# A change to a kernel

A Trainium2 kernel in Tile. Each change is traced through the code before it is run; then its result is given, and at the end why.

## The inputs

From the reference program:

~~~python
kernel_name = 'mk_cond_resid_d2_seqx_r4_52c477'
_drawn_inputs = setup_inputs
def setup_inputs(seed: int=0):
    np.random.seed(seed)
    _w = jnp.asarray
    def _rec_inputs():
        import jax
        import jax.numpy as jnp
        _rk = jax.random.key(seed)
        x = -0.000125 + 0.9999 * jax.random.normal(jax.random.fold_in(_rk, 1), (8, 256, 1024), jnp.float32)
        _lenS = 256 - jax.random.randint(jax.random.fold_in(_rk, 7), (8,), 0, max(1, 256 // 4) + 1, jnp.int32)
        _lenS2 = 256 - jax.random.randint(jax.random.fold_in(_rk, 8), (8,), 0, max(1, 256 // 4) + 1, jnp.int32)
        itok_B_0_7 = jax.random.randint(jax.random.fold_in(_rk, 11), (8,), 0, 8, jnp.int32)
        itok_B_0_15 = jax.random.randint(jax.random.fold_in(_rk, 12), (8,), 0, 16, jnp.int32)
        return (x, itok_B_0_7, itok_B_0_15)
    x, itok_B_0_7, itok_B_0_15 = _rec_inputs()
    def _L0_cond_setup():
        import jax, jax.numpy as jnp
        import numpy as np
        TOP_K = 2
        LANG_BIAS = 5.0
        SCALING = 32.0 / 16.0
        LANGUAGE_PAD_ID = -1
        key = jax.random.key(seed)
        ks = jax.random.split(key, 6)
        B, T, D, O, E, R = (4, 512, 1024, 1024, 8, 16)
        x = jax.random.normal(ks[0], (B, T, D), dtype=jnp.float32)
        language_ids = jax.random.randint(ks[1], (B,), 0, E).astype(jnp.int64)
        W = jax.random.normal(ks[2], (O, D), dtype=jnp.float32) * (1.0 / np.sqrt(D))
        Wr = jax.random.normal(ks[3], (E, D), dtype=jnp.float32) * (1.0 / np.sqrt(D))
        A = jax.random.normal(ks[4], (E, R, D), dtype=jnp.float32) * (1.0 / np.sqrt(D))
        Bm = jax.random.normal(ks[5], (O, R), dtype=jnp.float32) * 0.0
        Bm = jnp.broadcast_to(Bm, (E, O, R)) + jax.random.normal(ks[5], (E, O, R), dtype=jnp.float32) * 0.02
        return {'x': x, 'language_ids': language_ids, 'W': W, 'Wr': Wr, 'A': A, 'B': Bm}
    _L0_cond_all = _L0_cond_setup()
    _L0_cond_in = {k: v for k, v in _L0_cond_all.items() if k in ('W', 'Wr', 'A', 'B')}
    del _L0_cond_all
    def _L1_cond_setup():
        import jax, jax.numpy as jnp
        import numpy as np
        MAX_LORAS = 16
        IN, OUT = (1024, 1024)
        B, S = (8, 512)
        key = jax.random.key(seed)
        k1, k2, k3 = jax.random.split(key, 3)
        x = jax.random.normal(k1, (B, S, IN), dtype=jnp.float32)
        adapter_ids = jax.random.randint(k2, (B,), 0, MAX_LORAS)
        weight = jax.random.normal(k3, (MAX_LORAS, OUT, IN), dtype=jnp.float32) * 0.02
        return {'x': x, 'adapter_ids': adapter_ids, 'weight': weight}
    _L1_cond_all = _L1_cond_setup()
    _L1_cond_in = {k: v for k, v in _L1_cond_all.items() if k in ('weight',)}
    del _L1_cond_all
    return {'x': x, 'itok_B_0_7': itok_B_0_7, 'itok_B_0_15': itok_B_0_15, 'L0_cond_W': _L0_cond_in['W'], 'L0_cond_Wr': _L0_cond_in['Wr'], 'L0_cond_A': _L0_cond_in['A'], 'L0_cond_B': _L0_cond_in['B'], 'L1_cond_weight': _L1_cond_in['weight']}
def setup_inputs(seed=0):
    import zlib
    import numpy as np
    out = dict(_drawn_inputs(seed))
    spreads = {}
    factors = {'L0_cond_Wr': 4.977}
    for name, (base, spread) in spreads.items():
        noise = np.random.default_rng([zlib.crc32(name.encode()), seed]).standard_normal(out[name].shape)
        drawn = base * np.exp(spread * noise) if base else spread * noise
        out[name] = jnp.asarray(drawn.astype(out[name].dtype))
    for name, factor in factors.items():
        out[name] = (out[name] * factor).astype(out[name].dtype)
    return out
~~~

## The kernel

This version passes the check below.

~~~python
from contextlib import ExitStack
import concourse.bass as bass
import concourse.tile as tile
from concourse import mybir
from concourse.bass import ts
from concourse.masks import make_identity
from concourse._compat import with_exitstack
F32 = mybir.dt.float32
I32 = mybir.dt.int32
AF = mybir.ActivationFunctionType
ALU = mybir.AluOpType
AX = mybir.AxisListType
PSUM = bass.MemoryType.PSUM
P = 128
NE = 8
LANG_BIAS = 5.0
SCALING = 2.0
NEG = -3.0e38
@with_exitstack
def kernel_body(
    ctx: ExitStack,
    tc: tile.TileContext,
    xT: bass.AP,
    lang: bass.AP,
    adapt: bass.AP,
    wT: bass.AP,
    wrT: bass.AP,
    aT: bass.AP,
    bT: bass.AP,
    w1: bass.AP,
    out: bass.AP,
):
    nc = tc.nc
    D = O = 1024
    ER = aT.shape[2]
    E = NE
    R = ER // E
    NB = lang.shape[1]
    NAD = w1.shape[0]
    S = 256
    KC = D // P
    KH = KC // 2
    TB = 512
    NH = 2
    TH = 2 * TB
    Q = TB // 2
    C = TH // P
    G = 4
    EP = P // G
    KG = KC // G
    SH = S // 2
    OG = O // 2
    GH = OG // 2
    NGRP = NB * 2
    const = ctx.enter_context(tc.tile_pool(name="const", bufs=1))
    slots_p = ctx.enter_context(tc.tile_pool(name="slots", bufs=1))
    sub = ctx.enter_context(tc.tile_pool(name="sub", bufs=2))
    upool = ctx.enter_context(tc.tile_pool(name="upool", bufs=1))
    zpool = ctx.enter_context(tc.tile_pool(name="zpool", bufs=4))
    rpool = ctx.enter_context(tc.tile_pool(name="rpool", bufs=1))
    ps_acc = ctx.enter_context(tc.tile_pool(name="ps_acc", bufs=6, space=PSUM))
    ps_r = ctx.enter_context(tc.tile_pool(name="ps_r", bufs=1, space=PSUM))
    slot = [slots_p.tile([P, KH, TB], F32, name=f"slot{i}") for i in range(17)]
    wslot = [
        {"11": 0, "12": 1, "21": 2, "22": 3, "s1": 4},
        {"11": 4, "12": 1, "21": 0, "22": 2, "s1": 3},
    ]
    xslot = [{"11": 9, "12": 10, "21": 11, "22": 12}, {"11": 5, "12": 6, "21": 7, "22": 8}]
    yslot = [{"11": 13, "12": 14, "21": 15, "22": 16}, {"11": 9, "12": 10, "21": 11, "22": 12}]
    u3slot = [12, 8]
    rawslot = [(3, 1), (4, 0), (2, 7)]
    tslot = [[(6, 0), (6, 1), (5, 0)], [(5, 1), (8, 0), (8, 1)]]
    def wblk(h, ij):
        return slot[wslot[h][ij]]
    def xblk(h, ij):
        return slot[xslot[h][ij]]
    def quarter(blk, i, j):
        return blk[:, 2 * i : 2 * i + 2, j * Q : (j + 1) * Q]
    def yq(h, ij):
        return slot[yslot[h][ij]].rearrange("p k (c n) -> p k c n", c=2).rearrange(
            "p k c n -> p (k c) n"
        ).rearrange("p (q m) n -> p q m n", q=4)
    a_sb = const.tile([P, KC, ER], F32, name="a_sb")
    wr_sb = const.tile([P, KC, EP], F32, name="wr_sb")
    b_sb = const.tile([ER, O], F32, name="b_sb")
    ids = const.tile([P, 2, NB], I32, name="ids")
    def load_xk(h, i, j, k):
        nc.sync.dma_start(xblk(h, f"{i+1}{j+1}")[:, k, :], xT[h, i, j, :, k, :])
    def load_x(h, i, j):
        nc.sync.dma_start(xblk(h, f"{i+1}{j+1}"), xT[h, i, j])
    def load_w(h, i, j):
        nc.sync.dma_start(wblk(h, f"{i+1}{j+1}"), wT[i, j])
    for i in range(2):
        for k in range(KH):
            nc.scalar.dma_start(a_sb[:, i * KH + k, :], aT[:, i * KH + k, :])
            load_xk(0, i, 0, k)
    nc.scalar.dma_start(wr_sb, wrT)
    nc.scalar.dma_start(ids[:, 0, :], lang.partition_broadcast(P))
    nc.scalar.dma_start(ids[:, 1, :], adapt.partition_broadcast(P))
    load_w(0, 0, 0)
    load_x(0, 0, 1)
    load_x(0, 1, 1)
    load_w(0, 0, 1)
    nc.scalar.dma_start(b_sb, bT)
    load_w(0, 1, 0)
    load_w(0, 1, 1)
    ident = const.tile([P, P], F32, name="ident")
    make_identity(nc, ident)
    desc_i = const.tile([P, E], I32, name="desc_i")
    nc.gpsimd.iota(desc_i, pattern=[[-1, E]], base=E, channel_multiplier=0)
    ecol_i = const.tile([P, E], I32, name="ecol_i")
    nc.gpsimd.iota(ecol_i, pattern=[[1, E]], base=0, channel_multiplier=0)
    desc = const.tile([P, E], F32, name="desc")
    nc.vector.tensor_copy(desc, desc_i)
    ecol = const.tile([P, E], F32, name="ecol")
    nc.vector.tensor_copy(ecol, ecol_i)
    sel = const.tile([P, E], F32, name="sel")
    nc.vector.tensor_tensor(sel, ident[:, :E], ident[:, EP : EP + E], ALU.add)
    for g in range(2, G):
        nc.vector.tensor_tensor(sel, sel, ident[:, g * EP : g * EP + E], ALU.add)
    ids_f = const.tile([P, 2, NB], F32, name="ids_f")
    bias = const.tile([P, NB, E], F32, name="bias")
    aid_i = const.tile([P, NB], I32, name="aid_i")
    def use_ids():
        nc.vector.tensor_copy(ids_f, ids)
        nc.vector.tensor_tensor(
            bias,
            ids_f[:, 0, :].unsqueeze(2).to_broadcast([P, NB, E]),
            ecol.unsqueeze(1).to_broadcast([P, NB, E]),
            ALU.is_equal,
        )
        nc.vector.tensor_scalar(bias, bias, LANG_BIAS, None, ALU.mult)
        wrap = const.tile([P, NB], F32, name="wrap")
        nc.vector.tensor_scalar(wrap, ids_f[:, 1, :], 0.0, float(NAD), ALU.is_lt, ALU.mult)
        nc.vector.tensor_tensor(wrap, ids_f[:, 1, :], wrap, ALU.add)
        nc.vector.tensor_scalar(aid_i, wrap, 0.0, float(NAD - 1), ALU.max, ALU.min)
    def tt(out_, x, y, op):
        nc.vector.tensor_tensor(out_, x, y, op)
    def add(out_, x, y):
        tt(out_, x, y, ALU.add)
    def minus(out_, x, y):
        tt(out_, x, y, ALU.subtract)
    def add_identity(blk, start=0):
        d = blk
        d = bass.AP(d.tensor, d.offset, [d.ap[0], [TB + P, KH], [1, P]])
        add(d, d, ident.unsqueeze(1).to_broadcast([P, KH, P]))
    hT, lgT, gate8, hg = {}, {}, {}, {}
    ps_t = {}
    def project(h, j):
        ps_h = ps_r.tile([ER, TB], F32, name=f"ps_h_{h}_{j}", tag="r1")
        for k in range(KC):
            nc.tensor.matmul(
                ps_h,
                lhsT=a_sb[:, k, :],
                rhs=xblk(h, f"{k // KH + 1}{j+1}")[:, k % KH, :],
                start=(k == 0),
                stop=(k == KC - 1),
            )
        hT[h, j] = rpool.tile([ER, TB], F32, name=f"hT_{h}_{j}", tag=f"hT{j}")
        nc.scalar.copy(hT[h, j], ps_h)
    def route(h, j):
        ps_l = ps_r.tile([P, TB], F32, name=f"ps_l_{h}_{j}", tag="r2")
        for i in range(KG):
            for g in range(G):
                k = i * G + g
                nc.tensor.matmul(
                    ps_l[ts(g, EP), :],
                    lhsT=wr_sb[:, k, :],
                    rhs=xblk(h, f"{k // KH + 1}{j+1}")[:, k % KH, :],
                    start=(i == 0),
                    stop=(i == KG - 1),
                )
        lgT[h, j] = rpool.tile([P, TB], F32, name=f"lgT_{h}_{j}", tag=f"lgT{j}")
        nc.scalar.copy(lgT[h, j], ps_l)
    def logits(h):
        ps = ps_r.tile([P, C, E], F32, name=f"ps_t_{h}", tag="r2")
        for c in range(C):
            j, r = divmod(c, TB // P)
            nc.tensor.matmul(
                ps[:, c, :], lhsT=lgT[h, j][:, ts(r, P)], rhs=sel, start=True, stop=True
            )
        lg = rpool.tile([P, C, E], F32, name=f"lg_{h}", tag="lg")
        nbh, per = NB // NH, S // P
        add(
            lg.rearrange("p (b c) e -> p b c e", b=nbh),
            ps.rearrange("p (b c) e -> p b c e", b=nbh),
            bias[:, h * nbh : (h + 1) * nbh, :].unsqueeze(2).to_broadcast([P, nbh, per, E]),
        )
        gate8[h] = lg
    def first_max(src, h, n):
        m = rpool.tile([P, C], F32, name=f"m{n}_{h}", tag=f"m{n}")
        place = rpool.tile([P, C, E], F32, name=f"place{n}_{h}", tag=f"place{n}")
        first = rpool.tile([P, C], F32, name=f"first{n}_{h}", tag=f"first{n}")
        hot = rpool.tile([P, C, E], F32, name=f"hot{n}_{h}", tag=f"hot{n}")
        wide = [P, C, E]
        return m, hot, [
            lambda: nc.vector.tensor_reduce(m, src, AX.X, ALU.max),
            lambda: tt(place, src, m.unsqueeze(2).to_broadcast(wide), ALU.is_equal),
            lambda: tt(place, place, desc.unsqueeze(1).to_broadcast(wide), ALU.mult),
            lambda: nc.vector.tensor_reduce(first, place, AX.X, ALU.max),
            lambda: tt(hot, place, first.unsqueeze(2).to_broadcast(wide), ALU.is_equal),
        ]
    def gating(h):
        lg = gate8[h]
        m1, hot1, ops1 = first_max(lg, h, 1)
        rest = rpool.tile([P, C, E], F32, name=f"rest_{h}", tag="rest")
        m2, hot2, ops2 = first_max(rest, h, 2)
        dm = rpool.tile([P, C], F32, name=f"dm_{h}", tag="dm")
        ex = rpool.tile([P, C], F32, name=f"ex_{h}", tag="ex")
        den = rpool.tile([P, C], F32, name=f"den_{h}", tag="den")
        g1 = rpool.tile([P, C], F32, name=f"g1_{h}", tag="g1")
        g2 = rpool.tile([P, C], F32, name=f"g2_{h}", tag="g2")
        wide = [P, C, E]
        gate8[h] = hot1
        return ops1 + [
            lambda: nc.vector.scalar_tensor_tensor(rest, hot1, NEG, lg, ALU.mult, ALU.add)
        ] + ops2 + [
            lambda: minus(dm, m2, m1),
            lambda: nc.scalar.activation(ex, dm, AF.Exp),
            lambda: nc.vector.tensor_scalar(den, ex, 1.0, None, ALU.add),
            lambda: nc.vector.reciprocal(g1, den),
            lambda: nc.vector.tensor_scalar(g1, g1, SCALING, None, ALU.mult),
            lambda: tt(g2, g1, ex, ALU.mult),
            lambda: tt(hot1, hot1, g1.unsqueeze(2).to_broadcast(wide), ALU.mult),
            lambda: tt(hot2, hot2, g2.unsqueeze(2).to_broadcast(wide), ALU.mult),
            lambda: add(hot1, hot1, hot2),
        ]
    def apply_gates(h):
        hg[h] = rpool.tile([ER, TH], F32, name=f"hg_{h}", tag="hg")
        n = C // 2
        for j in range(2):
            gates = rpool.tile([P, n * E, R], F32, name=f"gates_{h}_{j}", tag=f"lgT{j}")
            nc.vector.tensor_copy(
                gates,
                gate8[h][:, j * n : (j + 1) * n, :]
                .rearrange("p c e -> p (c e)")
                .unsqueeze(2)
                .to_broadcast([P, n * E, R]),
            )
            ps_g = ps_r.tile([ER, TB], F32, name=f"ps_g_{h}_{j}", tag=f"r{j+1}")
            flat = gates.rearrange("p ce r -> p (ce r)")
            for c in range(n):
                nc.tensor.transpose(ps_g[:, ts(c, P)], flat[:, ts(c, ER)], ident)
            tt(hg[h][:, ts(j, TB)], ps_g, hT[h, j], ALU.mult)
    bdiff = const.tile([ER, OG + 3 * Q], F32, name="bdiff")
    def b_differences():
        minus(bdiff[:, :OG], b_sb[:, :OG], b_sb[:, OG:])
        for n, x in enumerate((b_sb[:, :OG], b_sb[:, OG:], bdiff[:, :OG])):
            minus(bdiff[:, OG + n * Q : OG + (n + 1) * Q], x[:, :Q], x[:, Q:])
    def b_part(rows):
        x = (b_sb[:, :OG], b_sb[:, OG:], bdiff[:, :OG])[rows]
        return x[:, :Q], x[:, Q:], bdiff[:, OG + rows * Q : OG + (rows + 1) * Q]
    todo = []
    def pump(n=1):
        for _ in range(n):
            if todo:
                todo.pop(0)()
    def flush():
        pump(len(todo))
    def halves(fn, out_, x, y):
        return [
            lambda c=c: fn(out_[:, 2 * c : 2 * c + 2, :], x[:, 2 * c : 2 * c + 2, :], y[:, 2 * c : 2 * c + 2, :])
            for c in range(2)
        ]
    subs = {}
    def make_subs(key, wb, xb):
        a = lambda i, j: quarter(wb, j, i)
        b = lambda i, j: quarter(xb, i, j)
        t = {}
        def op(name, fn, x, y):
            def run():
                bufs = 2 if name in ("s1", "s2", "t1", "t2") else 1
                t[name] = sub.tile([P, 2, Q], F32, name=f"{name}_{key}", tag=name, bufs=bufs)
                fn(t[name], *(t[v] if isinstance(v, str) else v for v in (x, y)))
            return run
        subs[key] = (a, b, t)
        return [
            op("s1", add, a(1, 0), a(1, 1)),
            op("s2", minus, "s1", a(0, 0)),
            op("t1", minus, b(0, 1), b(0, 0)),
            op("t2", minus, b(1, 1), "t1"),
            op("s3", minus, a(0, 0), a(1, 0)),
            op("t3", minus, b(1, 1), b(0, 1)),
            op("t4", minus, b(1, 0), "t2"),
            op("s4", minus, a(0, 1), "s2"),
        ]
    def product(key, base, dest, lora=None, tokens=None):
        a, b, t = subs.pop(key)
        bank = {}
        if lora is not None:
            up0, up1, up_d = b_part(lora)
            tok = lambda c: tokens[:, c * Q : (c + 1) * Q]
        def mm(name, lhs, rhs, first=False, up=None, c=0):
            if first:
                bank[name] = ps_acc.tile([P, 2, Q], F32, name=f"{name}_{key}", tag="acc")
            for k in range(2):
                for m in range(2):
                    nc.tensor.matmul(
                        bank[name][:, m, :],
                        lhsT=lhs[:, k, ts(m, P)],
                        rhs=rhs[:, k, :],
                        start=(first and k == 0 and m == 0),
                        stop=(k == 1),
                        skip_group_check=True,
                    )
            if up is not None and lora is not None:
                for m in range(2):
                    nc.tensor.matmul(
                        bank[name][:, m, :],
                        lhsT=up[:, ts(m, P)],
                        rhs=tok(c),
                        start=False,
                        stop=True,
                        skip_group_check=True,
                    )
            return bank[name]
        if lora is None:
            up0 = up1 = up_d = None
        u2 = upool.tile([P, 2, Q], F32, name=f"u2_{key}", tag="u2")
        u3 = upool.tile([P, 2, Q], F32, name=f"u3_{key}", tag="u3")
        A = mm("A", a(0, 0), b(0, 0), True)
        p1 = upool.tile([P, 3, 2, Q], F32, name=f"p1_{key}", tag="p1")
        if base is None:
            nc.scalar.copy(p1[:, 0], A)
            pump()
            p12 = p21 = p22 = p1[:, 0]
        else:
            add(p1, A.unsqueeze(1).to_broadcast([P, 3, 2, Q]), base[:, 1:4])
            p12, p21, p22 = p1[:, 0], p1[:, 1], p1[:, 2]
        B = mm("B", t["s2"], t["t2"], True)
        add(u2, B, p12)
        pump()
        A = mm("A", a(0, 1), b(1, 0), False, up0, 0)
        if base is None:
            nc.scalar.copy(dest[:, 0], A)
            pump()
        else:
            add(dest[:, 0], A, base[:, 0])
        pump()
        B = mm("B", t["s3"], t["t3"])
        add(u3, B, p22)
        pump()
        Cb = mm("C", t["s1"], t["t1"], True, up1, 1)
        add(dest[:, 3], Cb, u3)
        pump()
        B = mm("B", a(1, 1), t["t4"], False, up1, 0)
        add(dest[:, 2], B, p21)
        pump()
        Cb = mm("C", t["s4"], b(1, 1), False, up_d, 1)
        add(dest[:, 1], Cb, u2)
        flush()
    raws, tws, sums = {}, {}, {}
    def load_w1(n):
        b, g = divmod(n, 2)
        raws[n] = [slot[i] for i in rawslot[n % 3]]
        v = nc.sync.value_load(aid_i[0:1, b : b + 1], min_val=0, max_val=NAD - 1)
        for i in range(2):
            nc.sync.dma_start(raws[n][i], w1[bass.ds(v, 1), g, i].rearrange("a p k n -> p (a k) n"))
    def block(n, i, j):
        return raws[n][i][:, :, j * GH : (j + 1) * GH]
    def prep_w1(n):
        g = n % 2
        tws[n] = [slot[i].rearrange("p k (u n) -> p (k u) n", u=2)[:, 4 * v : 4 * v + 4, :] for i, v in tslot[g]]
        return [
            lambda: add_identity(raws[n][g]),
            lambda: minus(tws[n][0], block(n, 1, 1), block(n, 0, 1)),
            lambda: minus(block(n, 0, 1), block(n, 0, 1), block(n, 0, 0)),
            lambda: minus(tws[n][1], block(n, 1, 1), block(n, 0, 1)),
            lambda: minus(tws[n][2], block(n, 1, 0), tws[n][1]),
        ]
    def yhalf(b):
        h, r = divmod(b, NB // NH)
        j, c = divmod(r, 2)
        def half(i, k):
            blk = yq(h, f"{k+1}{j+1}")
            v = blk.rearrange("p (r c) m n -> p r c m n", c=2)[:, :, c]
            return v[:, :, :, i * SH : (i + 1) * SH]
        return half
    def prep_y(b):
        half = yhalf(b)
        def tile_of(i):
            t = sub.tile([P, 2, 2, SH], F32, name=f"sy{i}_{b}", tag=("s1", "s2", "t1", "t2")[i], bufs=2)
            sums[b].append(t)
            return t
        def s1():
            sums[b] = []
            add(tile_of(0), half(1, 0), half(1, 1))
        return [
            s1,
            lambda: minus(tile_of(1), sums[b][0], half(0, 0)),
            lambda: minus(tile_of(2), half(0, 0), half(1, 0)),
            lambda: minus(tile_of(3), half(0, 1), sums[b][1]),
        ]
    def adapter_group(n):
        b, g = divmod(n, 2)
        half = yhalf(b)
        s1, s2, s3, s4 = sums[b]
        t3, t2, t4n = tws.pop(n)
        t1 = block(n, 0, 1)
        bank = {}
        def mm(name, lhs, rhs, first=False):
            if first:
                bank[name] = ps_acc.tile([P, TB], F32, name=f"{name}1_{n}", tag="acc")
            for k in range(KH):
                nc.tensor.matmul(
                    bank[name][:, :GH],
                    lhsT=lhs[:, k // 2, k % 2, :],
                    rhs=rhs[:, k, :],
                    start=(first and k == 0),
                    stop=(k == KH - 1),
                    skip_group_check=True,
                )
            return bank[name][:, :GH]
        z = [zpool.tile([P, OG], F32, name=f"z_{n}_{i}", tag="z") for i in range(2)]
        p1 = upool.tile([P, GH], F32, name=f"q1_{n}", tag="p1")
        u2 = upool.tile([P, GH], F32, name=f"q2_{n}", tag="u2")
        u3 = upool.tile([P, GH], F32, name=f"q3_{n}", tag="u3")
        nc.scalar.copy(p1, mm("A", half(0, 0), block(n, 0, 0), True))
        pump()
        add(u2, mm("B", s2, t2, True), p1)
        pump()
        nc.scalar.copy(z[0][:, :GH], mm("A", half(0, 1), block(n, 1, 0)))
        pump()
        add(u3, mm("B", s3, t3), p1)
        pump()
        add(z[1][:, GH:], mm("C", s1, t1, True), u3)
        pump()
        add(z[1][:, :GH], mm("B", half(1, 1), t4n), p1)
        pump()
        add(z[0][:, GH:], mm("C", s4, block(n, 1, 1)), u2)
        flush()
        for i in (1, 0):
            r = b * S + i * SH
            nc.sync.dma_start(out[r : r + SH, ts(g, OG)], z[i])
        if n + 3 < NGRP:
            load_w1(n + 3)
    ctx.enter_context(tc.manual_schedule())
    w0 = lambda ij: wblk(0, ij)
    add_identity(w0("11"))
    for f in make_subs("0_1", w0("11"), xblk(0, "11")):
        f()
    use_ids()
    b_differences()
    add_identity(w0("22"))
    project(0, 0)
    route(0, 0)
    project(0, 1)
    route(0, 1)
    for h in range(NH):
        W = lambda ij, h=h: wblk(h, ij)
        X = lambda ij, h=h: xblk(h, ij)
        y11, y12, y21, y22 = (yq(h, ij) for ij in ("11", "12", "21", "22"))
        u3 = slot[u3slot[h]].rearrange("p k (c n) -> p (k c) n", c=2).rearrange(
            "p (q m) n -> p q m n", q=4
        )
        if h == 0:
            logits(0)
            todo += gating(0)
        todo += make_subs(f"{h}_2", W("12"), X("21"))
        todo += halves(add, W("s1"), W("21"), W("22"))
        product(f"{h}_1", None, y21)
        if h == 0:
            apply_gates(0)
            for i in range(2):
                for j in range(2):
                    load_x(1, i, j)
        todo += halves(minus, X("12"), X("12"), X("11"))
        todo += halves(minus, W("11"), W("s1"), W("11"))
        todo += make_subs(f"{h}_5", W("s1"), X("12"))
        tok = hg[h][:, :TB], hg[h][:, TB:]
        product(f"{h}_2", y21, y11, 0, tok[0])
        todo += halves(minus, W("12"), W("12"), W("11"))
        todo += make_subs(f"{h}_3", W("12"), X("22"))
        product(f"{h}_5", None, y22, 1, tok[1])
        if h == 0:
            load_w(1, 0, 0)
        todo += halves(minus, X("12"), X("22"), X("12"))
        todo += halves(minus, X("11"), X("12"), X("11"))
        todo += make_subs(f"{h}_6", W("11"), X("12"))
        product(f"{h}_3", None, y12, 2, tok[1])
        if h == 0:
            load_w(1, 0, 1)
            project(1, 0)
            route(1, 0)
        else:
            load_w1(0)
        todo += halves(minus, X("21"), X("21"), X("12"))
        todo += halves(minus, W("21"), W("22"), W("11"))
        todo += make_subs(f"{h}_7", W("21"), X("11"))
        y12b, y21b, y22b = (slot[yslot[h][ij]] for ij in ("12", "21", "22"))
        todo += halves(add, y12b, y12b, y22b)
        product(f"{h}_6", y21, y21)
        if h == 0:
            load_w(1, 1, 0)
            project(1, 1)
            route(1, 1)
        todo += make_subs(f"{h}_4", W("22"), X("21"))
        todo += halves(add, y12b, y12b, y21b)
        product(f"{h}_7", y21, u3)
        todo += halves(add, y22b, y22b, slot[u3slot[h]])
        if h == 0:
            load_w(1, 1, 1)
            todo += [lambda: add_identity(wblk(1, "11"))]
            todo += make_subs("1_1", wblk(1, "11"), xblk(1, "11"))
            logits(1)
            todo += gating(1)
        else:
            load_w1(1)
            todo += prep_w1(0)
            todo += prep_y(0)
        product(f"{h}_4", u3, y21, 1, tok[0])
        if h == 0:
            apply_gates(1)
            add_identity(wblk(1, "22"))
        else:
            load_w1(2)
    for n in range(NGRP):
        if n + 1 < NGRP:
            todo += prep_w1(n + 1)
        if n % 2 and n + 1 < NGRP:
            todo += prep_y((n + 1) // 2)
        adapter_group(n)
def kernel(
    x,
    itok_B_0_7,
    itok_B_0_15,
    L0_cond_W,
    L0_cond_Wr,
    L0_cond_A,
    L0_cond_B,
    L1_cond_weight,
):
    import numpy as np
    import concourse.bacc as bacc
    from concourse.bass_utils import run_bass_kernel_spmd
    x, W, Wr, A, Bm, W1 = (
        np.asarray(v) for v in (x, L0_cond_W, L0_cond_Wr, L0_cond_A, L0_cond_B, L1_cond_weight)
    )
    NB, S, D = x.shape
    O = W.shape[0]
    E, R, _ = A.shape
    def k_major(m):
        return m.T.reshape(D // P, P, m.shape[0]).transpose(1, 0, 2)
    arrays = {
        "xT": x.reshape(2, 2, 512, 2, 4, P).transpose(0, 3, 1, 5, 4, 2),
        "lang": np.asarray(itok_B_0_7).reshape(1, NB),
        "adapt": np.asarray(itok_B_0_15).reshape(1, NB),
        "wT": W.reshape(2, 512, 2, 4, P).transpose(0, 2, 4, 3, 1),
        "wrT": np.concatenate([k_major(Wr), np.zeros((P, D // P, P // 4 - E), Wr.dtype)], 2),
        "aT": k_major(A.reshape(E * R, D)),
        "bT": Bm.transpose(0, 2, 1).reshape(E * R, O),
        "w1": W1.reshape(-1, 2, O // 2, 2, 4, P).transpose(0, 1, 3, 5, 4, 2),
    }
    arrays = {f"{n}_dram": np.ascontiguousarray(a) for n, a in arrays.items()}
    nc = bacc.Bacc("TRN2", target_bir_lowering=False, num_devices=1)
    args = [
        nc.dram_tensor(n, a.shape, mybir.dt.from_np(a.dtype), kind="ExternalInput").ap()
        for n, a in arrays.items()
    ]
    args.append(nc.dram_tensor("out_dram", (NB * S, O), F32, kind="ExternalOutput").ap())
    with tile.TileContext(nc) as tc:
        kernel_body(tc, *args)
    r = run_bass_kernel_spmd(nc, [arrays], core_ids=[0])
    return r.results[0]["out_dram"].reshape(NB, S, O)
~~~

## The check

Each version is built for the chip and then run in the instruction-level simulator with its race detector on. The run must end, and the outputs must be finite and agree with the reference within bounds. A version can fail by a data race, a semaphore race, a deadlock, NaN or inf, wrong values, a read of memory that it has not written, or a refusal by the build. The simulator fills memory that was never written with NaN and refuses most reads of bytes that still belong to an earlier tile. Tile gives a tile its slot at its first write; tiles of one tag take their slots in the order in which the code first writes them, while other ready work may be reordered; a deadlock over slots is found when the kernel is built.

## Change 1, to the kernel above

~~~diff
--- before.py
+++ after.py
@@ -251,12 +251,11 @@
         x = (b_sb[:, :OG], b_sb[:, OG:], bdiff[:, :OG])[rows]
         return x[:, :Q], x[:, Q:], bdiff[:, OG + rows * Q : OG + (rows + 1) * Q]
     todo = []
-    def pump(n=1):
-        for _ in range(n):
-            if todo:
-                todo.pop(0)()
+    def pump(left):
+        for _ in range(-(-len(todo) // (left + 1))):
+            todo.pop(0)()
     def flush():
-        pump(len(todo))
+        pump(0)
     def halves(fn, out_, x, y):
         return [
             lambda c=c: fn(out_[:, 2 * c : 2 * c + 2, :], x[:, 2 * c : 2 * c + 2, :], y[:, 2 * c : 2 * c + 2, :])
@@ -322,30 +321,29 @@
         p1 = upool.tile([P, 3, 2, Q], F32, name=f"p1_{key}", tag="p1")
         if base is None:
             nc.scalar.copy(p1[:, 0], A)
-            pump()
+            pump(6)
             p12 = p21 = p22 = p1[:, 0]
         else:
             add(p1, A.unsqueeze(1).to_broadcast([P, 3, 2, Q]), base[:, 1:4])
             p12, p21, p22 = p1[:, 0], p1[:, 1], p1[:, 2]
         B = mm("B", t["s2"], t["t2"], True)
         add(u2, B, p12)
-        pump()
+        pump(5)
         A = mm("A", a(0, 1), b(1, 0), False, up0, 0)
         if base is None:
             nc.scalar.copy(dest[:, 0], A)
-            pump()
         else:
             add(dest[:, 0], A, base[:, 0])
-        pump()
+        pump(4)
         B = mm("B", t["s3"], t["t3"])
         add(u3, B, p22)
-        pump()
+        pump(3)
         Cb = mm("C", t["s1"], t["t1"], True, up1, 1)
         add(dest[:, 3], Cb, u3)
-        pump()
+        pump(2)
         B = mm("B", a(1, 1), t["t4"], False, up1, 0)
         add(dest[:, 2], B, p21)
-        pump()
+        pump(1)
         Cb = mm("C", t["s4"], b(1, 1), False, up_d, 1)
         add(dest[:, 1], Cb, u2)
         flush()
@@ -416,17 +414,17 @@
         u2 = upool.tile([P, GH], F32, name=f"q2_{n}", tag="u2")
         u3 = upool.tile([P, GH], F32, name=f"q3_{n}", tag="u3")
         nc.scalar.copy(p1, mm("A", half(0, 0), block(n, 0, 0), True))
-        pump()
+        pump(6)
         add(u2, mm("B", s2, t2, True), p1)
-        pump()
+        pump(5)
         nc.scalar.copy(z[0][:, :GH], mm("A", half(0, 1), block(n, 1, 0)))
-        pump()
+        pump(4)
         add(u3, mm("B", s3, t3), p1)
-        pump()
+        pump(3)
         add(z[1][:, GH:], mm("C", s1, t1, True), u3)
-        pump()
+        pump(2)
         add(z[1][:, :GH], mm("B", half(1, 1), t4n), p1)
-        pump()
+        pump(1)
         add(z[0][:, GH:], mm("C", s4, block(n, 1, 1)), u2)
         flush()
         for i in (1, 0):
@@ -459,8 +457,8 @@
         todo += make_subs(f"{h}_2", W("12"), X("21"))
         todo += halves(add, W("s1"), W("21"), W("22"))
         product(f"{h}_1", None, y21)
-        if h == 0:
-            apply_gates(0)
+        apply_gates(h)
+        if h == 0:
             for i in range(2):
                 for j in range(2):
                     load_x(1, i, j)
@@ -510,7 +508,6 @@
             todo += prep_y(0)
         product(f"{h}_4", u3, y21, 1, tok[0])
         if h == 0:
-            apply_gates(1)
             add_identity(wblk(1, "22"))
         else:
             load_w1(2)
~~~

### Trace

1. The diff, hunk by hunk.
- `pump(left)` now pops `ceil(len(todo)/(left+1))` entries; `flush()` becomes `pump(0)`, which pops everything.
- `product`: seven pumping points when `base is None` (6,5,4,3,2,1,flush) and six otherwise (5,4,3,2,1,flush). Touched through the popped entries: `sub` tags `s1..s4`, `t1..t4`, slot blocks, y blocks, gating tiles.
- `adapter_group`: the same counts, touching tslot halves, raw blocks and `sub` tags `s1,s2,t1,t2`.
- `apply_gates(h)` now follows `product(f"{h}_1")` for both h; `apply_gates(1)` is removed after `0_4`. Tags `hg`, `lgT0/1`, `r1`, `r2`.

2. `pump` arithmetic. `pump(0)` pops ceil(n/1)=n, so `flush` empties the list. On an empty list ceil(0)=0, so nothing is popped from nothing. For n ≥ 1 the count never exceeds n. Closed.

3. `apply_gates` move. `hg` has bufs=1. Is `hg[1]` written while `hg[0]` is needed? `tok` for h=0 is last used in `product("0_4")`, which is traced before `product("1_1")`. `product("1_1", None, y21)` takes no tokens, and `tok = hg[h]...` comes after the new call. `gate8[1]` is finished by the flush in `0_4`. `hT[1,j]` comes from `project(1,j)` in h=0 and has no later writer. `ps_g` takes r1 and r2 after `ps_h`, `ps_l` and `ps_t` have been drained by their copies. Closed.

4. In-place block updates that now come earlier. Does a popped entry change a block the running product still reads?
- `0_2` reads W12, X21, y21; its todo writes X12 and W11.
- `_5` reads the s1 block and X12; its todo writes W12.
- `_3` reads W12, X22, y22; its todo writes X12 and X11.
- `_6` reads W11, X12, y21; its todo writes X21, W21, y12.
- `_7` reads W21, X11, y21; its todo writes y12 and reads y21.
- `_4` reads W22, X21, u3; its todo writes y22.

None collide, and each list is flushed inside its own product, so the loads keep their places. Closed.

5. `sub` slots. `bufs = 2 if name in ("s1", "s2", "t1", "t2") else 1`, so `s3,t3,t4,s4` own one slot each. Their readers in the running product are `mm("B", t["s3"], t["t3"])` between pump(4) and pump(3), `mm("B", a(1, 1), t["t4"], ...)` between pump(2) and pump(1), and `mm("C", t["s4"], ...)` after pump(1). The next key's tile of such a tag can take its slot only once that reader has finished. Where do the next key's writes now fall?

6. `0_1`: 20 gating + 8 subs + 2 halves = 30. Pops 5,5,4,4,4,4,4. s3 is index 24, in the group after `dest[:, 2]`; t4 and s4 are 26 and 27, in the flush. All are after their readers. Closed.

7. `0_2` and `0_3`: 12 entries, pops 2,2,2,2,2,2; s3,t3 come after `dest[:, 2]`, t4,s4 in the flush. `0_5`: 10 entries, pops 2,2,2,1,1,1,1; s3 after `u3`, t3 after `dest[:, 3]`, t4 after `dest[:, 2]`, s4 in the flush. Closed.

8. `0_6`: 14 entries, pops 3,3,2,2,2,2. Index 11 is s4 of `0_7`, traced after `add(dest[:, 2], B, p21)` but before `mm("C", t["s4"], ...)` of `0_6`. Is that a cycle? That matmul needs `add(dest[:, 3], Cb, u3)`, which is already ahead on VectorE, so TensorE can run on and release s4. No cycle between in-order engines. A builder walking one global order would already stop here; the printed lines do not show that.

9. `0_7`: 10 entries, pops 2,2,2,2,1,1. t4 and s4 of `0_4` land after `add(dest[:, 3], Cb, u3)`. The t4 reader needs `add(u3, B, p22)` and the s4 reader needs `add(dest[:, 3], ...)`; both are ahead on VectorE. No cycle.

10. `0_4`, h=0: 2 (`y22b`) + 1 (`add_identity`) + 8 (`make_subs("1_1")`) + 20 gating = 31. `base` is u3, so the first point is pump(5): ceil(31/6)=6, indices 0–5 (y22, y22, identity, s1, s2, t1). pump(4): ceil(25/5)=5, indices 6–10: t2, s3, t3, t4, s4 of `1_1`. All five are traced before `mm("B", t["s3"], t["t3"])` and `add(u3, B, p22)` of `0_4`.

11. Follow those five on VectorE.
- s3 and t3 of `1_1` wait for the s3/t3 matmul of `0_4`. It follows `add(u2, B, p12)`, already ahead, so it runs and releases them.
- t4 of `1_1` waits for `mm("B", a(1, 1), t["t4"], False, ...)` of `0_4`. With `first=False` that matmul accumulates into the same `bank["B"]` that `add(u3, B, p22)` must read first; otherwise u3 would contain the t4 product. So it waits for `add(u3, ...)`.
- `add(u3, B, p22)` is a VectorE instruction traced behind the t4 write. The Trainium skill, in its PSUM page, states that the VectorE queue is strict FIFO.

The cycle is: t4 write of `1_1` → slot release by the `0_4` t4 matmul → `add(u3)` → behind the t4 write in the VectorE queue. s4 has a similar one: its reader follows `add(dest[:, 3], Cb, u3)`, also behind it.

12. Could other slots break the cycle? t4 has one buffer, and its holder `t4_0_4` was written during `0_7` and has exactly that reader. `bank["B"]` is one tile, so no second bank exists. Could VectorE take `add(u3)` first? `ctx.enter_context(tc.manual_schedule())` precedes all of this, and the interleaving through `todo` only has meaning if the engine keeps code order. Only a scheduler that moved `add(u3)` over the blocked write would escape.

13. How was the old version clear here? It popped one entry per point, five in all, reaching only s2 of `1_1` (index 4) before the flush. So s3 onward came after every reader.

14. Remaining places. `1_1`: 10 entries, pops 2,2,2,1,1,1,1; s3,t3 after `dest[:, 0]`, t4 after `add(u3)`, s4 after `dest[:, 3]`: each reader's VectorE predecessor is ahead, so no cycle. `1_4`: 2 + 5 + 4 entries use slots 3, 1, 6, 5 and two-buffer tags; product `1_4` reads slots 2, 7 and 8. Closed. `adapter_group`: 5 or 9 entries write the other tslot set and a different raw pair, and `sums` has two buffers. Closed.

15. Weighing. Values and the gate move hold. The single-buffered t4 slot in `0_4` closes a wait cycle on every run that keeps code order on VectorE, and it is met before any output. The forecast is a deadlock, most likely reported by the build; the remaining chance is a scheduler that reorders around the blocked write.

Verdict before the run: it deadlocks (chance of passing: 10 in 100).

### Result

The version deadlocked.

~~~text
DeadlockException: Deadlock detected!
Tile t4_1_1_784 (needed by I-785, InstTensorTensor from kernel.py::138) is waiting for a slot of tag 't4' of pool 'sub' (bufs=1); all of that tag's slots are held by t4_0_4_705.
If the tiles on a line above must be live at the same time, raise bufs= for their tag or give some of them another tag.
  line 558, in kernel: with tile.TileContext(nc) as tc:
~~~

## Trying a fix

Steps 10 and 11 found it: `t4_1_1_784` is the index-9 entry popped at `pump(4)` in `0_4`, and `t4_0_4_705` holds the only `t4` slot. Queueing `gating(1)` ahead of `make_subs("1_1", ...)` puts those single-slot writes behind their readers and keeps the even pumping.

~~~diff
--- before.py
+++ after.py
@@ -499,8 +499,8 @@
         if h == 0:
             load_w(1, 1, 1)
+            logits(1)
+            todo += gating(1)
             todo += [lambda: add_identity(wblk(1, "11"))]
             todo += make_subs("1_1", wblk(1, "11"), xblk(1, "11"))
-            logits(1)
-            todo += gating(1)
         else:
             load_w1(1)
~~~

The 31 entries pop as 6, 5, 5, 5, 5, 5. `make_subs("1_1", ...)` takes indices 23 to 30, so `s3`, `t3`, `t4` and `s4` all fall in the flush, after every reader in `0_4`. `add_identity` still precedes them, and `gating(1)` still follows `logits(1)`. No space is added. The other early slot write, `s4` in `0_6`, has its reader's VectorE predecessors ahead. A fault hidden later remains possible but looks unlikely. Chance of passing: 91 in 100.

The patched version passed the check.

The pass confirms that the order of `todo` caused the deadlock; the patched version was not run on a chip. It cures the fault and keeps the even pumping, but prepares `1_1` only from `pump(1)` on. The forecast's "The other early slot write" is false: `0_7` also writes `t4` and `s4` of `0_4` ahead of the reads that free those slots, as `1_1` does with `s3`, `t3`, `t4` and `s4` of `1_2`. Those waits close no cycle. Giving `t4` and `s4` two slots each takes 4 KiB more per partition, which may not fit: the printed SBUF tiles already take about 207 KiB, and the Trainium skill's SBUF page gives about 208 KiB as usable.

## Why change 1 failed

A write that waits for a slot may stand ahead of the slot's last reader on another engine, but not if this reader needs, directly or through other waits and in-order queues, that write or an instruction behind it on its own in-order engine. The rule comes from the code, with its `tc.manual_schedule()`, and the message. Before the change, one entry per point kept the single-buffered writes of `1_1` in `0_4` for `flush()`.

On a chip. The build stops while the instructions are being ordered, so no program exists and nothing reaches a chip.

The trace in hindsight. Steps 10 and 11 decided it, and they hold.

Steps 4 and 7 treat `0_3` as if it had a base. The code calls `product(f"{h}_3", None, y12, 2, tok[1])`, so it reads no y22, and its 12 entries pop 2,2,2,2,2,1,1: s3 and t3 land after `dest[:, 3]`, t4 after `dest[:, 2]` and s4 in the flush, each still after its reader. Step 3 says that a copy drains `ps_t`; the `add` in `logits` does. Step 14 says of `adapter_group` "5 or 9 entries"; with `NGRP` = 16 the last group, n = 15, has 0, which changes nothing. Step 4 leaves out the write of slot 4 by `add_identity` in `0_4`, and step 14's slots for `1_4` leave out the two `y22b` entries, which write slot 12 and read slot 8, and `prep_y(0)`, which reads slots 13 and 15; none of these writes touches a block that the running product reads.

The first result settles step 8's doubt: `t4_0_4`, first written in `0_7`, already holds its slot, so ordering got past `0_6`. The pass agrees, since the patched version keeps the early s4 write there. The first result also settles step 12's: the scheduler did not move `add(u3)` ahead. That step rested partly on unseen builder behaviour. The similar s4 cycle of step 11 is not named in the message; in the patched version s4 of `1_1` falls in the flush, so that cycle is gone too.

To carry over. When a change moves writes that must wait for a slot earlier, count where each lands, and check whether the last reader of the tile that holds the slot is now behind that write on the same in-order engine, or waits, directly or through other waits, on an instruction that is.
